# Rescheduling of the first layer's mix/relu chain, the weight split and the hidden-state split across engines in the two-layer cross-attention kernel

A Trainium2 kernel in raw Bass, reviewed for correctness before it was run.

## The reference

~~~python
import numpy as np
import jax
import jax.numpy as jnp
def _softmax(x, axis=-1):
    return jax.nn.softmax(x, axis=axis)
def _gelu(x):
    return jax.nn.gelu(x, approximate=True)
def _silu(x):
    return jax.nn.silu(x)
def _sigmoid(x):
    return jax.nn.sigmoid(x)
def _layernorm(x, axis=-1, eps=1e-05):
    m = jnp.mean(x, axis=axis, keepdims=True)
    v = jnp.var(x, axis=axis, keepdims=True)
    return (x - m) / jnp.sqrt(v + eps)
def _scatter_add(tgt, idx, src, axis=0):
    return tgt.at[idx].add(src)
def _segment_sum(src, seg, n):
    return jax.ops.segment_sum(src, seg, n)
kernel_name = 'mk_xattn_seq_d2_seqx_r8_39a634'
def setup_inputs(seed: int=0):
    np.random.seed(seed)
    _w = jnp.asarray
    def _rec_inputs():
        import jax
        import jax.numpy as jnp
        _rk = jax.random.key(seed)
        x = 7.22e-05 + 1 * jax.random.normal(jax.random.fold_in(_rk, 1), (16, 64, 256), jnp.float32)
        _lenS = 64 - jax.random.randint(jax.random.fold_in(_rk, 7), (16,), 0, max(1, 64 // 4) + 1, jnp.int32)
        _lenS2 = 64 - jax.random.randint(jax.random.fold_in(_rk, 8), (16,), 0, max(1, 64 // 4) + 1, jnp.int32)
        _ctx_2048P = jax.random.normal(jax.random.fold_in(_rk, 11), (16, 16, 256), jnp.float32)
        _ctx_2048c = jax.random.dirichlet(jax.random.fold_in(_rk, 511), 0.3 * jnp.ones((16,), jnp.float32), (16, 64))
        _ctx_2048t = jnp.einsum('bsk,bkd->bsd', _ctx_2048c, _ctx_2048P)
        _ctx_2048t = _ctx_2048t * jax.lax.rsqrt(jnp.mean(jnp.square(_ctx_2048t)) + 1e-12) * 0.953939
        ctx_2048 = 4.13588e-05 + 0.999923 * (_ctx_2048t + 0.3 * jax.random.normal(jax.random.fold_in(_rk, 611), (16, 64, 256), jnp.float32))
        _validS = jnp.arange(64)[None, :] < _lenS[:, None]
        _validS2 = jnp.arange(64)[None, :] < _lenS2[:, None]
        _causal = jnp.tril(jnp.ones((64, 64), dtype=bool))
        mask_BxS2_bf1 = jnp.ones((16, 64), dtype=bool)
        return (x, ctx_2048, mask_BxS2_bf1)
    x, ctx_2048, mask_BxS2_bf1 = _rec_inputs()
    def _L0_xattn_setup():
        import jax, jax.numpy as jnp
        import numpy as np
        B, C, N = (8, 64, 256)
        key = jax.random.key(seed)
        ks = jax.random.split(key, 7)
        s = 1.0 / np.sqrt(C)
        return {'x': jax.random.normal(ks[0], (B, C, N), dtype=jnp.float32), 'y': jax.random.normal(ks[1], (B, C, N), dtype=jnp.float32), 'w_qk': jax.random.normal(ks[2], (C, C), dtype=jnp.float32) * s, 'w_v': jax.random.normal(ks[3], (C, C), dtype=jnp.float32) * s, 'b_v': jax.random.normal(ks[4], (C,), dtype=jnp.float32) * s, 'w_t': jax.random.normal(ks[5], (C, C), dtype=jnp.float32) * s, 'b_t': jax.random.normal(ks[6], (C,), dtype=jnp.float32) * s}
    _L0_xattn_all = _L0_xattn_setup()
    _L0_xattn_in = {k: v for k, v in _L0_xattn_all.items() if k in ('w_qk', 'w_v', 'b_v', 'w_t', 'b_t')}
    del _L0_xattn_all
    def _L1_xattn_setup():
        import jax, jax.numpy as jnp
        import numpy as np
        D = 256
        H = 16
        HD = D // H
        INNER = 4 * D
        EPS = 1e-05
        def layer_norm(x, w, b):
            mu = jnp.mean(x, axis=-1, keepdims=True)
            var = jnp.mean(jnp.square(x - mu), axis=-1, keepdims=True)
            return (x - mu) * jax.lax.rsqrt(var + EPS) * w + b
        key = jax.random.key(seed)
        ks = jax.random.split(key, 12)
        B, LQ, LK = (4, 128, 256)
        std = 0.02
        inp = {'hidden_states': jax.random.normal(ks[0], (B, LQ, D), jnp.float32), 'encoder_hidden_states': jax.random.normal(ks[1], (B, LK, D), jnp.float32), 'encoder_attention_mask': jnp.ones((B, LK), dtype=bool), 'ln1_w': jnp.ones((D,), jnp.float32), 'ln1_b': jnp.zeros((D,), jnp.float32), 'q_w': jax.random.normal(ks[2], (D, D), jnp.float32) * std, 'q_b': jnp.zeros((D,), jnp.float32), 'k_w': jax.random.normal(ks[3], (D, D), jnp.float32) * std, 'k_b': jnp.zeros((D,), jnp.float32), 'v_w': jax.random.normal(ks[4], (D, D), jnp.float32) * std, 'v_b': jnp.zeros((D,), jnp.float32), 'cproj_w': jax.random.normal(ks[5], (D, D), jnp.float32) * std, 'cproj_b': jnp.zeros((D,), jnp.float32), 'ln2_w': jnp.ones((D,), jnp.float32), 'ln2_b': jnp.zeros((D,), jnp.float32), 'fc_w': jax.random.normal(ks[6], (D, INNER), jnp.float32) * std, 'fc_b': jnp.zeros((INNER,), jnp.float32), 'proj_w': jax.random.normal(ks[7], (INNER, D), jnp.float32) * std, 'proj_b': jnp.zeros((D,), jnp.float32)}
        return inp
    _L1_xattn_all = _L1_xattn_setup()
    _L1_xattn_in = {k: v for k, v in _L1_xattn_all.items() if k in ('ln1_w', 'ln1_b', 'q_w', 'q_b', 'k_w', 'k_b', 'v_w', 'v_b', 'cproj_w', 'cproj_b', 'ln2_w', 'ln2_b', 'fc_w', 'fc_b', 'proj_w', 'proj_b')}
    del _L1_xattn_all
    return {'x': x, 'ctx_2048': ctx_2048, 'mask_BxS2_bf1': mask_BxS2_bf1, 'L0_xattn_w_qk': _L0_xattn_in['w_qk'], 'L0_xattn_w_v': _L0_xattn_in['w_v'], 'L0_xattn_b_v': _L0_xattn_in['b_v'], 'L0_xattn_w_t': _L0_xattn_in['w_t'], 'L0_xattn_b_t': _L0_xattn_in['b_t'], 'L1_xattn_ln1_w': _L1_xattn_in['ln1_w'], 'L1_xattn_ln1_b': _L1_xattn_in['ln1_b'], 'L1_xattn_q_w': _L1_xattn_in['q_w'], 'L1_xattn_q_b': _L1_xattn_in['q_b'], 'L1_xattn_k_w': _L1_xattn_in['k_w'], 'L1_xattn_k_b': _L1_xattn_in['k_b'], 'L1_xattn_v_w': _L1_xattn_in['v_w'], 'L1_xattn_v_b': _L1_xattn_in['v_b'], 'L1_xattn_cproj_w': _L1_xattn_in['cproj_w'], 'L1_xattn_cproj_b': _L1_xattn_in['cproj_b'], 'L1_xattn_ln2_w': _L1_xattn_in['ln2_w'], 'L1_xattn_ln2_b': _L1_xattn_in['ln2_b'], 'L1_xattn_fc_w': _L1_xattn_in['fc_w'], 'L1_xattn_fc_b': _L1_xattn_in['fc_b'], 'L1_xattn_proj_w': _L1_xattn_in['proj_w'], 'L1_xattn_proj_b': _L1_xattn_in['proj_b']}
def reference(x, ctx_2048, mask_BxS2_bf1, L0_xattn_w_qk, L0_xattn_w_v, L0_xattn_b_v, L0_xattn_w_t, L0_xattn_b_t, L1_xattn_ln1_w, L1_xattn_ln1_b, L1_xattn_q_w, L1_xattn_q_b, L1_xattn_k_w, L1_xattn_k_b, L1_xattn_v_w, L1_xattn_v_b, L1_xattn_cproj_w, L1_xattn_cproj_b, L1_xattn_ln2_w, L1_xattn_ln2_b, L1_xattn_fc_w, L1_xattn_fc_b, L1_xattn_proj_w, L1_xattn_proj_b):
    import jax
    import jax.numpy as jnp
    def _L0_xattn_ref(x, y, w_qk, w_v, b_v, w_t, b_t):
        import jax, jax.numpy as jnp
        import numpy as np
        B, C, N = (8, 64, 256)
        x_q = jnp.einsum('oc,bcn->bno', w_qk, y)
        x_k = jnp.einsum('oc,bcn->bon', w_qk, x)
        x_v = jnp.einsum('oc,bcn->bon', w_v, x) + b_v[None, :, None]
        energy = jnp.einsum('bnc,bcm->bnm', x_q, x_k)
        attention = jax.nn.softmax(energy, axis=-1)
        attention = attention / (1e-07 + attention.sum(axis=1, keepdims=True))
        x_r = jnp.einsum('bcn,bnm->bcm', x_v, attention)
        x_r = jax.nn.relu(jnp.einsum('oc,bcn->bon', w_t, x - x_r) + b_t[None, :, None])
        return x + x_r
    def _L1_xattn_ref(hidden_states, encoder_hidden_states, encoder_attention_mask, ln1_w, ln1_b, q_w, q_b, k_w, k_b, v_w, v_b, cproj_w, cproj_b, ln2_w, ln2_b, fc_w, fc_b, proj_w, proj_b):
        import jax, jax.numpy as jnp
        import numpy as np
        D = 256
        H = 16
        HD = D // H
        INNER = 4 * D
        EPS = 1e-05
        def layer_norm(x, w, b):
            mu = jnp.mean(x, axis=-1, keepdims=True)
            var = jnp.mean(jnp.square(x - mu), axis=-1, keepdims=True)
            return (x - mu) * jax.lax.rsqrt(var + EPS) * w + b
        B, LQ, _ = hidden_states.shape
        LK = encoder_hidden_states.shape[1]
        residual = hidden_states
        x = layer_norm(hidden_states, ln1_w, ln1_b)
        q = (x @ q_w + q_b).reshape(B, LQ, H, HD).transpose(0, 2, 1, 3)
        k = (encoder_hidden_states @ k_w + k_b).reshape(B, LK, H, HD).transpose(0, 2, 1, 3)
        v = (encoder_hidden_states @ v_w + v_b).reshape(B, LK, H, HD).transpose(0, 2, 1, 3)
        scale = 1.0 / np.sqrt(HD).astype(np.float32)
        scores = jnp.einsum('bhqd,bhkd->bhqk', q, k) * scale
        mask = encoder_attention_mask[:, None, None, :]
        mask_value = jnp.finfo(scores.dtype).min
        scores = jnp.where(mask, scores, mask_value)
        attn = jax.nn.softmax(scores, axis=-1)
        out = jnp.einsum('bhqk,bhkd->bhqd', attn, v)
        out = out.transpose(0, 2, 1, 3).reshape(B, LQ, D)
        out = out @ cproj_w + cproj_b
        hidden = out + residual
        residual = hidden
        y = layer_norm(hidden, ln2_w, ln2_b)
        y = jax.nn.gelu(y @ fc_w + fc_b, approximate=True)
        y = y @ proj_w + proj_b
        return residual + y
    x = _L0_xattn_ref(x, ctx_2048, L0_xattn_w_qk, L0_xattn_w_v, L0_xattn_b_v, L0_xattn_w_t, L0_xattn_b_t)
    x = _L1_xattn_ref(x, ctx_2048, mask_BxS2_bf1, L1_xattn_ln1_w, L1_xattn_ln1_b, L1_xattn_q_w, L1_xattn_q_b, L1_xattn_k_w, L1_xattn_k_b, L1_xattn_v_w, L1_xattn_v_b, L1_xattn_cproj_w, L1_xattn_cproj_b, L1_xattn_ln2_w, L1_xattn_ln2_b, L1_xattn_fc_w, L1_xattn_fc_b, L1_xattn_proj_w, L1_xattn_proj_b)
    return x
_drawn_inputs = setup_inputs
def setup_inputs(seed=0):
    import zlib
    import numpy as np
    out = dict(_drawn_inputs(seed))
    spreads = {'L1_xattn_ln1_w': (1.0, 0.6),
     'L1_xattn_ln1_b': (0.0, 0.8),
     'L1_xattn_q_b': (0.0, 0.8),
     'L1_xattn_k_b': (0.0, 0.8),
     'L1_xattn_v_b': (0.0, 0.345),
     'L1_xattn_cproj_b': (0.0, 0.1),
     'L1_xattn_ln2_w': (1.0, 0.6),
     'L1_xattn_ln2_b': (0.0, 0.8),
     'L1_xattn_fc_b': (0.0, 0.282),
     'L1_xattn_proj_b': (0.0, 0.1)}
    factors = {'L1_xattn_q_w': 8.0, 'L1_xattn_k_w': 8.0}
    for name, (base, spread) in spreads.items():
        noise = np.random.default_rng([zlib.crc32(name.encode()), seed]).standard_normal(out[name].shape)
        drawn = base * np.exp(spread * noise) if base else spread * noise
        out[name] = jnp.asarray(drawn.astype(out[name].dtype))
    for name, factor in factors.items():
        out[name] = (out[name] * factor).astype(out[name].dtype)
    return out
~~~

## The kernel before

This version passed the check below.

Parts that the change does not touch are left out, as marked.

~~~python
from contextlib import ExitStack
import concourse.bass as bass
from concourse import mybir
F32 = mybir.dt.float32
F32R = mybir.dt.float32r
U8 = mybir.dt.uint8
ALU = mybir.AluOpType
ACT = mybir.ActivationFunctionType
AX = mybir.AxisListType
P = 128
BANK = 512
EXP_LN_SET = 6
FLOAT_MIN = -3.4028234663852886e38
LN_EPS = 1e-5
COLSUM_EPS = 1e-7
LN1_W, LN1_B, Q_B, K_B, V_B, LN2_W, LN2_B = range(0, 14, 2)
FC_B = 14
L0_BV, L0_BT = 22, 23
VEC_ROWS = 24
def xattn_two_layers(nc, A, out):
    B, C, D = A["x"].shape
    H = 16
    HD = D // H
    FF = A["L1_xattn_fc_w"].shape[1]
    N = B // 2
    HALVES = 2
    NH = N // HALVES
    TOK = NH * P
    G = D // P
    J = P // (2 * HD)
    HP = G * J
    M = FF // P
    SCALE = float(HD) ** -0.5
    W = 2 * BANK
    WPARTS = 2 * G * FF // W
    with ExitStack() as ctx:
        def sb(name, shape, dt=F32):
            return ctx.enter_context(nc.sbuf_tensor(name, shape, dt))
        def sem(name):
            return ctx.enter_context(nc.semaphore(name))
# ... lines 41 to 103 left out
        psum = ctx.enter_context(nc.psum_tensor("psum", [P, 8, BANK], F32))
        PROJ0, ENERGY, MIX, WTX, TURN, FILL = 0, 1, 3, 5, 6, 7
        MLP_BANKS = [4, 5, 4, 5]
        SETUP_WT, SETUP_GRAM, SETUP_WTV, SETUP_VEC0, SETUP_WTBV, SETUP_VEC = 6, 5, 3, 4, 4, 6
        PROBST, HEADS = 4, 6
# ... lines 109 to 121 left out
        S = {k: sem(k) for k in (
# ... lines 123 to 132 left out
        def bank(n):
            return psum[:, n, :]
        def halfbank(n, k):
            return psum[:, n, k * D:(k + 1) * D]
        def col(i):
# ... lines 138 to 140 left out
        LOADS = [(0, 1), (1, NH), (NH, N)]
# ... lines 142 to 147 left out
        AT = N + 1
        STEPS = range(-1, AT + N + 3)
        UNITS = [(kind, h, i) for h in range(HALVES) for kind in ("ctx", "keys", "values") for i in range(2)]
        FILL_E = {0: 1}
        FILL_A = {-1: 0, 1: 3, 2: 5, 4: 6, 6: 7, AT + 1: 10, AT + 2: 11}
        FILL_B = {0: 2, 1: 4, N: 8}
        FILL_C = {N: 9}
        UNITS_BEFORE = [8, 10]
        WARM_UP = 6
        SPLIT = {1: 0, 2: 1, 4: 2, 6: 3}
        MLP = {AT + 6.6: [("fc", 0), ("fc", 1)], AT + 7: [("fc", 2)], AT + 7.3: [("fc", 3)],
# ... lines 159 to 163 left out
        def load_vec(eng, layer, name, at, done):
# ... lines 165 to 168 left out
            else:
                dst, src = vec_rows[at:at + v.shape[0] // P, :], v.rearrange("(r p) -> r p", p=P)
            eng.dma_start(dst, src).then_inc(done, 16)
        def load_twice(eng, name, w, done):
            src = A["L0_xattn_" + name].rearrange("(o c) m -> o c m", o=1).broadcast_to([2, C, C])
            eng.dma_start(w[:], src).then_inc(done, 16)
        def load_weight(eng, name, w, s):
            eng.dma_start(w[:], A["L1_xattn_" + name].rearrange("(g p) n -> p g n", p=P)).then_inc(w_loaded[s], 16)
# ... lines 177 to 180 left out
        def _(sp):
            load_twice(sp, "w_t", wt0, wt_loaded)
            load_twice(sp, "w_v", wv0, wv0_loaded)
            load_pairs(sp, "x", rows, x_loaded, 0)
            load_pairs(sp, "x", rows, x_loaded, 1)
            load_weight(sp, "k_w", wk, "k")
            for name, at in (("ln1_w", LN1_W), ("ln1_b", LN1_B), ("q_b", Q_B), ("k_b", K_B), ("v_b", V_B),
                             ("ln2_w", LN2_W), ("ln2_b", LN2_B), ("fc_b", FC_B)):
                load_vec(sp, 1, name, at, vec_loaded)
            load_weight(sp, "v_w", wv, "v")
            load_pairs(sp, "ctx_2048", ys, y_loaded, 2)
            load_pairs(sp, "x", rows, x_loaded, 2)
            load_weight(sp, "q_w", wq, "q")
            load_weight(sp, "cproj_w", wc, "c")
            fc = A["L1_xattn_fc_w"].rearrange("(g p) n -> g p n", p=P)
            pj = A["L1_xattn_proj_w"].rearrange("(a m p) n -> a p m n", p=P, m=W // D)
            for c in range(WPARTS):
                wait(sp, "part_lo", 2 * c)
                if c < G:
                    sp.dma_start(wstage[:], fc[c]).then_inc(w_loaded["part"], 16)
                else:
                    sp.dma_start(wstage[:].rearrange("p (m n) -> p m n", n=D), pj[c - G]
                                 ).then_inc(w_loaded["part"], 16)
            for n in range(N):
                wait(sp, "out_ready", n + 1)
                sp.dma_start(pairs(out, n, n + 1), rows[:, n:n + 1, :]).then_inc(stored, 16)
            sp.wait_ge(stored, N * 16)
        @block.gpsimd
        def _(pool):
# ... lines 210 to 218 left out
            for e in range(2):
                src = A["mask_BxS2_bf1"].rearrange("(n e) k -> e n k", e=2)[e:e + 1].broadcast_to([C, N, C])
                pool.dma_start(mask8[e * C:(e + 1) * C, :, :], src).then_inc(w_loaded["mask"], 16)
            pool.wait_ge(zeros_ready, 3)
            def inverse_std(name, n):
                wait(pool, name + "_meanvar", n + 1)
                pool.tensor_scalar(vareps[:], mv[:, n % 2, 1:2], LN_EPS, 1.0, ALU.add,
                                   ALU.mult).then_inc(S[name + "_vareps"], 1)
                wait(pool, name + "_vareps", n + 1)
                wait(pool, name + "_normed", n - 1)
                pool.tensor_tensor(rstd[:, n % 2, :], vareps[:], half_power[:], ALU.pow).then_inc(S[name + "_rstd"], 1)
            def low_part(c, b):
                wait(pool, "part_hi", c + 1)
                hi, lo = (wfc, wpj)[c // G]
                if c < G:
                    hi, lo, src = (x[:, b * BANK:(b + 1) * BANK] for x in (hi[:, c, :], lo[:, c, :], wstage))
                else:
                    m = (c - G) * (W // D) + b * (BANK // D)
                    hi, lo = (x[:, m:m + BANK // D, :] for x in (hi, lo))
                    src = wstage[:, b * BANK:(b + 1) * BANK].rearrange("p (m n) -> p m n", n=D)
                pool.tensor_tensor(lo, src, hi.bitcast(F32), ALU.subtract).then_inc(S["part_lo"], 1)
            def residual(n):
                wait(pool, "relu_out", n + 1)
                pool.tensor_tensor(rows[:, n, :], rows[:, n, :], rout[:], ALU.add).then_inc(S["x1_ready"], 1)
            def first_norm(n):
                inverse_std("x1", n)
                if n == 0:
                    pool.wait_ge(w_loaded["cb"], 16)
                    pool.wait_ge(w_loaded["pb"], 16)
                wait(pool, "x1_normed", n + 1)
                pool.tensor_tensor(rows[:, n, :], rows[:, n, :], cproj_b[:], ALU.add).then_inc(S["x1_plus_bias"], 1)
            for t in STEPS:
                n = t
                if 0 <= n < N:
                    for e in range(2):
                        wait(pool, "rowsum_inv", 2 * n + e + 1)
                        wait(pool, "mixed", 2 * (n - 2) + e + 1)
                        for j in range(2):
                            pool.tensor_scalar(us[:, n % 2, e, j, :], uext[:, n % 2, j, e * C:e * C + P],
                                               rinv[:, n % 2, e, j:j + 1], 1.0, ALU.mult,
                                               ALU.mult).then_inc(S["scaled_u"], 1)
                if t in SPLIT:
                    low_part(SPLIT[t], 0)
                if 0 <= t - 2 < N - 1:
                    residual(t - 2)
                if t == 0:
                    for name, w, s in (("cproj_b", cproj_b, "cb"), ("proj_b", proj_b, "pb")):
                        src = A["L1_xattn_" + name].rearrange("(o d) -> o d", o=1).broadcast_to([P, D])
                        pool.dma_start(w[:], src).then_inc(w_loaded[s], 16)
                if 0 <= t - 2 < N - 1:
                    first_norm(t - 2)
                if t == N:
                    residual(N - 1)
                    first_norm(N - 1)
                if t in SPLIT:
                    low_part(SPLIT[t], 1)
                n = t - AT - 2
                if 0 <= n < N:
                    inverse_std("hid", n)
                    wait(pool, "hid_rstd", n + 1)
                    pool.tensor_scalar(shift[:, n % 2, :], mv[:, n % 2, 0:1], rstd[:, n % 2, :], -1.0, ALU.mult,
                                       ALU.mult).then_inc(S["hid_shift"], 1)
                n = t - AT - 3
                if 0 <= n < N:
                    wait(pool, "hid_hi", n + 1)
                    cols = slice(n * P, (n + 1) * P)
                    pool.tensor_tensor(hidT[1][:, :, cols], hidf[:], hidT[0][:, :, cols].bitcast(F32),
                                       ALU.subtract).then_inc(S["hid_lo"], 1)
                n = t - AT + 1
                if 0 <= n < N:
                    wait(pool, "probs_inv", n + 1)
                    heads = probs[:, n % 2, :].rearrange("p (h k) -> p h k", h=H)
                    pool.tensor_tensor(heads, heads, pinv[:, n % 2, :].unsqueeze(2).broadcast_to([P, H, C]),
                                       ALU.mult).then_inc(S["probs_ready"], 1)
                n = t - AT - 2
                if 0 <= n < N:
                    wait(pool, "hid_normed", n + 1)
                    pool.tensor_tensor(rows[:, n, :], rows[:, n, :], proj_b[:], ALU.add).then_inc(S["hid_plus_bias"], 1)
        def gelu(act, h, unit):
            k = M * h + unit[1]
# ... lines 299 to 303 left out
        def _(act):
            load_twice(act, "w_qk", wqk, wqk_loaded)
            load_pairs(act, "ctx_2048", ys, y_loaded, 0)
            load_pairs(act, "ctx_2048", ys, y_loaded, 1)
            def identity(dst, src, bias, scale, done):
                act.activation(dst, src, ACT.Identity, bias=bias, scale=scale).then_inc(S[done], 1)
            def fill(unit):
                kind, h, i = unit
# ... lines 312 to 323 left out
                if kind == "values":
# ... lines 325 to 328 left out
                    for e in range(2):
                        src = psum[e * C:(e + 1) * C, FILL, :].rearrange("p (a i b d) -> p a i b d", a=2, b=2, d=HD)
                        for b in range(2):
                            act.copy(vals[b * C:(b + 1) * C, n:n + 2, e, :, b * HD:(b + 1) * HD],
                                     src[:, :, :, b, :]).then_inc(S["values_ready"], 1)
            def energy_exp(n, e):
                wait(act, "energy_max", 2 * n + e + 1)
                wait(act, "mixed", 2 * (n - 2) + e + 1)
                for j in range(2):
                    act.activation(att[:, n % 2, e, j, :], halfbank(ENERGY + e, j), ACT.Exp,
                                   bias=nmax[:, n % 2, e, j:j + 1],
                                   accum_out=rsum[:, n % 2, e, j:j + 1]).then_inc(S["energy_exp"], 1)
            act.add_instruction(mybir.InstLoadActFuncSet(name=nc.get_next_instruction_name(),
                                                         act_func_set_id=EXP_LN_SET, ins=[], outs=[]))
            def mlp_units(at):
                for u in MLP.get(at, []):
                    if u[0] == "fc":
                        gelu(act, 0, u)
            def relu(n):
                wait(act, "relu_in", n + 1)
                wait(act, "x1_ready", n)
                if n == 0:
                    act.wait_ge(vec0_ready, 1)
                act.activation(rout[:], rin[:, n % 2, :], ACT.Relu, bias=col(L0_BT)).then_inc(S["relu_out"], 1)
            def norm_weight(n):
                wait(act, "x1_turned", n + 1)
# ... lines 355 to 357 left out
                for g in range(G):
                    identity(x1T[:, g, (n % NH) * P:(n % NH + 1) * P], psum[:, TURN, g * P:(g + 1) * P],
                             col(LN1_B + g), col(LN1_W + g), "x1t_ready")
            def queries_bias(h, g):
                wait(act, "queries_made", G * h + g + 1)
                identity(queries[:, g, h * TOK:(h + 1) * TOK], bank(FILL), col(Q_B + g), 1.0, "queries_ready")
            for t in STEPS:
                for u in units(FILL_E, t):
                    fill(u)
                if 0 <= t < N:
                    energy_exp(t, 0)
                if 0 <= t < N:
                    energy_exp(t, 1)
                if 0 <= t - 2 < N - 1:
                    relu(t - 2)
                for u in units(FILL_A, t):
                    fill(u)
                n = t - 1
                if 0 <= n < N:
                    wait(act, "mixed", 2 * n + 2)
                    for e in range(2):
                        act.activation(csln[e * C:(e + 1) * C, :],
                                       psum[(1 - e) * C:(2 - e) * C, MIX + n % 2, e * D:(e + 1) * D], ACT.Ln,
                                       bias=COLSUM_EPS).then_inc(S["colsum_ln"], 1)
                    wait(act, "colsum_ln", 2 * n + 2)
                    wait(act, "mix_normed", 2 * n)
                    act.activation(csinv[:], csln[:], ACT.Exp, scale=-1.0).then_inc(S["colsum_inv"], 1)
                for u in units(FILL_B, t):
                    fill(u)
# ... lines 387 to 392 left out
                if t == N:
                    relu(N - 1)
                for u in units(FILL_C, t):
                    fill(u)
# ... lines 397 to 402 left out
                if 0 <= n < N:
                    wait(act, "heads_made", n + 1)
                    for g in range(G):
                        identity(hdT[:, g, :], psum[:, HEADS, g * P:(g + 1) * P], col(V_B + g), 1.0, "heads_ready")
                mlp_units(t)
                n = t - AT - 3
                if 0 <= n < N:
                    wait(act, "hid_turned", n + 1)
                    wait(act, "hid_lo", n)
                    for g in range(G):
                        identity(hidf[:, g, :], psum[:, FILL, g * P:(g + 1) * P], col(LN2_B + g), col(LN2_W + g),
                                 "hidf_ready")
                n = t - AT + 1
                if 0 <= n < N:
                    wait(act, "scores_shifted", n + 1)
                    act.activation(probs[:, n % 2, :], probs[:, n % 2, :], ACT.Exp,
                                   scale=SCALE).then_inc(S["probs_exp"], 1)
                mlp_units(t + 0.3)
                n = t - AT
                if 0 <= n < N:
                    wait(act, "probs_turned", n + 1)
                    for k in range(2):
                        half = prT[:, k * HP // 2:(k + 1) * HP // 2, :]
                        act.copy(half.rearrange("p a t -> p (a t)"), bank(PROBST + k)).then_inc(S["probst_ready"], 1)
                if t == AT:
                    queries_bias(1, 1)
                n = t - AT - 2
                if 0 <= n < N:
                    wait(act, "hid_shift", n + 1)
                    wait(act, "hid_turned", n - 1)
                    act.activation(hn[:, n % 2, :], rows[:, n, :], ACT.Identity, bias=shift[:, n % 2, :],
                                   scale=rstd[:, n % 2, :]).then_inc(S["hid_normed"], 1)
                mlp_units(t + 0.6)
# ... lines 436 to 438 left out
        def _(dve):
# ... lines 440 to 446 left out
            def diagonal(dst, b, done):
                for e in range(2):
                    r = slice(e * C, (e + 1) * C)
                    dve.tensor_copy(dst[r, r], psum[r, b, 0:C]).then_inc(done, 1)
            dve.wait_ge(wt_turned, 1)
            diagonal(wtT, SETUP_WT, wt_ready)
            dve.wait_ge(gram_made, 1)
            diagonal(gram, SETUP_GRAM, gram_ready)
            dve.wait_ge(vec0_turned, 1)
            dve.tensor_copy(vec[:, L0_BV:VEC_ROWS], psum[:, SETUP_VEC0, 0:VEC_ROWS - L0_BV]).then_inc(vec0_ready, 1)
            dve.wait_ge(wtv_made, 1)
            diagonal(wtvT, SETUP_WTV, wtv_ready)
            dve.wait_ge(vec0_ready, 1)
            dve.tensor_scalar(bv_cols[:], ones[:], col(L0_BV), None, ALU.mult).then_inc(bv_ready, 1)
            def mean_var(name, n):
                dve.bn_stats(stats[:], rows[:, n, :]).then_inc(S[name + "_stats"], 1)
                wait(dve, name + "_stats", n + 1)
                dve.bn_aggr(mv[:, n % 2, :], stats[:]).then_inc(S[name + "_meanvar"], 1)
            def rowsum_inv(n, e):
                wait(dve, "energy_exp", 2 * (2 * n + e + 1))
                wait(dve, "scaled_u", 4 * (n - 1))
                dve.reciprocal(rinv[:, n % 2, e, :], rsum[:, n % 2, e, :]).then_inc(S["rowsum_inv"], 1)
            def mix_normed(n):
                wait(dve, "colsum_inv", n + 1)
                for e in range(2):
                    dve.tensor_tensor(mixn[e * C:(e + 1) * C, :],
                                      psum[e * C:(e + 1) * C, MIX + n % 2, e * D:(e + 1) * D],
                                      csinv[e * C:(e + 1) * C, :], ALU.mult).then_inc(S["mix_normed"], 1)
            def relu_in(n):
                wait(dve, "mix_normed", 2 * n + 2)
                wait(dve, "wtx_made", n + 1)
                wait(dve, "relu_out", n - 1)
                dve.tensor_tensor(rin[:, n % 2, :], halfbank(WTX, 0), mixn[:],
                                  ALU.subtract).then_inc(S["relu_in"], 1)
            def x1_norm(n):
                wait(dve, "x1_rstd", n + 1)
                wait(dve, "x1_turned", n - 1)
                dve.tensor_scalar(xn[:, n % 2, :], rows[:, n, :], mv[:, n % 2, 0:1], rstd[:, n % 2, :], ALU.subtract,
                                  ALU.mult).then_inc(S["x1_normed"], 1)
            def hidden(n):
                wait(dve, "attn_made", n + 1)
                wait(dve, "x1_plus_bias", n + 1)
                dve.tensor_tensor(rows[:, n, :], halfbank(HEADS, 0), rows[:, n, :],
                                  ALU.add).then_inc(S["hidden_ready"], 1)
            def hidden_mean_var(n):
                wait(dve, "hidden_ready", n + 1)
                mean_var("hid", n)
            def split_ff(h, m):
                k = M * h + m
# ... lines 496 to 499 left out
                dve.tensor_tensor(ff[1][:, m, :], act_ff[:, k % 2, :], ff[0][:, m, :].bitcast(F32),
                                  ALU.subtract).then_inc(S["ff_lo"], 1)
            def result(h, i):
                n = NH * h + i
                wait(dve, "mlp_made", n + 1)
                wait(dve, "hid_plus_bias", n + 1)
                dve.tensor_tensor(rows[:, n, :], halfbank(MLP_BANKS[i], 0), rows[:, n, :],
                                  ALU.add).then_inc(S["out_ready"], 1)
            def mlp_unit(h, unit):
                (split_ff if unit[0] == "fc" else result)(h, unit[1])
            for t in STEPS:
                n = t
                if 0 <= n < N:
                    for e in range(2):
                        wait(dve, "energy_made", 2 * n + e + 1)
                        wait(dve, "energy_exp", 2 * (2 * (n - 2) + e + 1))
                        dve.tensor_reduce(nmax[:, n % 2, e, :], bank(ENERGY + e).rearrange("p (j m) -> p j m", j=2),
                                          AX.X, ALU.max, negate=True).then_inc(S["energy_max"], 1)
                n = t + 1
                if 0 <= n < N:
                    wait(dve, "proj_made", n + 1)
                    dve.tensor_copy(gx[:, n % 2, :], halfbank(PROJ0, 0)).then_inc(S["proj_ready"], 1)
                    wait(dve, "scaled_u", 4 * (n - 1))
                    if n == 0:
                        dve.wait_ge(wtbv_made, 1)
                        dve.tensor_copy(wtbv[:], psum[:, SETUP_WTBV, 0:P]).then_inc(wtbv_ready, 1)
                        dve.wait_ge(wtbv_ready, 1)
                        dve.wait_ge(zeros_ready, 3)
                    dst = uext[:, n % 2, :, :].rearrange("p j (b c) -> p j b c", b=3)[:, :, 0:3:2, :]
                    dve.tensor_tensor(dst, halfbank(PROJ0, 1).rearrange("p (j b c) -> p j b c", j=2, b=2),
                                      wtbv[:].rearrange("p (b c) -> p b c", b=2).unsqueeze(1)
                                      .broadcast_to([P, 2, 2, C]), ALU.add).then_inc(S["proj_ready"], 1)
                if 0 <= t < N:
                    rowsum_inv(t, 0)
                if 0 <= t - 2 < N - 1:
                    mix_normed(t - 2)
                if 0 <= t < N:
                    rowsum_inv(t, 1)
                if 0 <= t - 2 < N - 1:
                    relu_in(t - 2)
                if 0 <= t - 3 < N - 2:
                    x1_norm(t - 3)
                if t == 0:
                    dve.wait_ge(vec_turned, 1)
                    dve.tensor_copy(vec[:, 0:L0_BV], psum[:, SETUP_VEC, 0:L0_BV]).then_inc(vec_ready, 1)
                    dve.wait_ge(parity_ready, 1)
                    dve.wait_ge(vec_ready, 1)
                    for g in range(G):
                        dve.tensor_scalar(keys_b[:, g, :], parity[:], col(K_B + g), None,
                                          ALU.mult).then_inc(keys_b_ready, 1)
                if t in SPLIT:
                    c = SPLIT[t]
                    dve.wait_ge(w_loaded["part"], 16 * (c + 1))
                    k = c % G
                    hi = wfc[0][:, k, :] if c < G else wpj[0][:, k * (W // D):(k + 1) * (W // D), :]
                    src = wstage[:] if c < G else wstage[:].rearrange("p (m n) -> p m n", n=D)
                    dve.tensor_copy(hi, src).then_inc(S["part_hi"], 1)
                if t == 5:
                    dve.wait_ge(w_loaded["mask"], 32)
                    dve.tensor_scalar(maskadd[:], mask8[:], -1.0, -FLOAT_MIN, ALU.add,
                                      ALU.mult).then_inc(mask_ready, 1)
                n = t - 2
                if 0 <= n < N - 1:
                    wait(dve, "x1_ready", n + 1)
                    mean_var("x1", n)
                if t == N:
                    x1_norm(N - 2)
                    mix_normed(N - 1)
                    relu_in(N - 1)
                if 0 <= t - AT - 2 < N:
                    hidden(t - AT - 2)
                n = t - AT + 1
                s = n % 2
                if 0 <= n < N:
                    def heads():
                        return probs[:, s, :].rearrange("p (h k) -> p h k", h=H)
                    wait(dve, "scores_made", n + 1)
# ... lines 577 to 585 left out
                    if t == N:
                        wait(dve, "x1_ready", N)
                        mean_var("x1", N - 1)
                    wait(dve, "scores_max", n + 1)
                    dve.tensor_tensor(heads(), heads(), smax[:].unsqueeze(2).broadcast_to([P, H, C]),
                                      ALU.subtract).then_inc(S["scores_shifted"], 1)
                    if t == N:
                        x1_norm(N - 1)
                if 0 <= t - AT - 2 < N:
                    hidden_mean_var(t - AT - 2)
                for u in MLP.get(t, []):
                    mlp_unit(0, u)
                n = t - AT - 3
                if 0 <= n < N:
                    wait(dve, "hidf_ready", 2 * n + 2)
                    dve.tensor_copy(hidT[0][:, :, n * P:(n + 1) * P], hidf[:]).then_inc(S["hid_hi"], 1)
                n = t - AT + 1
                if 0 <= n < N:
                    wait(dve, "probs_exp", n + 1)
                    dve.tensor_reduce(psums[:, s, :], heads(), AX.X, ALU.add).then_inc(S["probs_sum"], 1)
                    wait(dve, "probs_sum", n + 1)
                    wait(dve, "probs_ready", n - 1)
                    dve.reciprocal(pinv[:, s, :], psums[:, s, :]).then_inc(S["probs_inv"], 1)
                for u in MLP.get(t + 0.3, []) + MLP.get(t + 0.6, []):
                    mlp_unit(0, u)
            for m in range(M):
                mlp_unit(1, ("fc", m))
            for i in range(NH):
                mlp_unit(1, ("pj", i))
        @block.tensor
        def _(pe):
            def mm(dst, lhsT, rhs, start=True, stop=True):
                return pe.matmul(dst, lhsT, rhs, start=start, stop=stop)
            pe.wait_ge(ones_ready, 1)
            for _ in range(WARM_UP):
                mm(psum[:, ENERGY, 0:P], ones[:], ones[:])
            pe.wait_ge(ident_ready, 1)
            pe.wait_ge(wt_loaded, 16)
            for r in (slice(0, C), slice(C, P)):
                ins = mm(psum[r, SETUP_WT, 0:C], wt0[r, :], ident[r, r])
            ins.then_inc(wt_turned, 1)
            pe.wait_ge(wqk_loaded, 16)
            for r in (slice(0, C), slice(C, P)):
                ins = mm(psum[r, SETUP_GRAM, 0:C], wqk[r, :], wqk[r, :])
            ins.then_inc(gram_made, 1)
            pe.wait_ge(vec0_loaded, 2 * 16)
            pe.transpose(psum[:, SETUP_VEC0, 0:VEC_ROWS - L0_BV], vec0_rows[:],
                         ident[0:VEC_ROWS - L0_BV, 0:VEC_ROWS - L0_BV]).then_inc(vec0_turned, 1)
            pe.wait_ge(wv0_loaded, 16)
# ... lines 635 to 643 left out
            def fill(i):
# ... lines 645 to 656 left out
                if kind == "keys":
                    pe.wait_ge(w_loaded["k"], 16)
                    wait(pe, "ctx_ready", 2 * (h + 1))
                    for c in range(G):
                        ins = mm(bank(FILL), wk[:, c, k * P:(k + 1) * P], ctxT[:, c, :], c == 0, c == G - 1)
                    ins.then_inc(S["keys_made"], 1)
                if kind == "values":
                    pe.wait_ge(w_loaded["v"], 16)
                    for a in range(2):
                        tok = slice((2 * k + a) * P, (2 * k + a + 1) * P)
                        for c in range(G):
                            ins = mm(halfbank(FILL, a), ctxT[:, c, tok], wv[:, c, :], c == 0, c == G - 1)
                    ins.then_inc(S["values_made"], 1)
            def mlp_unit(h, unit):
                kind, i = unit
                if kind == "fc":
                    k = M * h + i
                    if k < 4:
                        wait(pe, "scores_masked", N)
                    wait(pe, "gelu_ready", k - 3)
                    wait(pe, "hid_lo", NH * (h + 1))
                    if k == 0:
                        wait(pe, "part_lo", 2 * WPARTS)
                    for c in range(G):
                        for a, b in ((0, 0), (0, 1), (1, 0)):
                            ins = mm(bank(k % 4), wfc[a][:, c, i * P:(i + 1) * P],
                                     hidT[b][:, c, h * TOK:(h + 1) * TOK], c == 0 and a + b == 0,
                                     c == G - 1 and (a, b) == (1, 0))
                    ins.then_inc(S["fc_made"], 1)
                else:
                    b0 = MLP_BANKS[i]
                    wait(pe, "probst_ready", 2 * N)
                    wait(pe, "out_ready", NH * h + i - 1)
                    for m in range(M):
                        if i == 0:
                            wait(pe, "ff_lo", M * h + m + 1)
                        for a, b in ((0, 0), (0, 1), (1, 0)):
                            ins = mm(halfbank(b0, 0), ff[a][:, m, i * P:(i + 1) * P], wpj[b][:, m, :],
                                     m == 0 and a + b == 0, m == M - 1 and (a, b) == (1, 0))
                    ins.then_inc(S["mlp_made"], 1)
            def wtx(n):
                wait(pe, "relu_in", n)
                mm(halfbank(WTX, 0), wtT[:], rows[:, n, :]).then_inc(S["wtx_made"], 1)
            def turn_x1(n):
                wait(pe, "x1_normed", n + 1)
                wait(pe, "x1t_ready", 2 * n)
                for g in range(G):
                    ins = pe.transpose(psum[:, TURN, g * P:(g + 1) * P], xn[:, n % 2, g * P:(g + 1) * P], ident[:])
                ins.then_inc(S["x1_turned"], 1)
            def make_queries(h, g):
# ... lines 707 to 712 left out
                for c in range(G):
                    ins = mm(bank(FILL), wq[:, c, g * P:(g + 1) * P], x1T[:, c, :], c == 0, c == G - 1)
                ins.then_inc(S["queries_made"], 1)
            for t in STEPS:
                n = t
                if 0 <= n < N:
                    for e in range(2):
                        wait(pe, "proj_ready", 2 * n + 1)
                        wait(pe, "energy_exp", 2 * (2 * (n - 1) + e + 1))
                        landed(pe, y_loaded, n)
                        r = slice(e * C, (e + 1) * C)
# ... lines 724 to 729 left out
                if 0 <= n < N:
# ... lines 731 to 733 left out
                    wait(pe, "proj_ready", 2 * n)
                    mm(halfbank(PROJ0, 0), gram[:], rows[:, n, :])
                    if n == 0:
                        pe.wait_ge(wtv_ready, 2)
                    for j in range(2):
                        ins = mm(psum[:, PROJ0, D + j * P:D + (j + 1) * P], rows[:, n, j * P:(j + 1) * P], wtvT[:])
                    ins.then_inc(S["proj_made"], 1)
                    if n == 0:
                        pe.wait_ge(bv_ready, 1)
                        mm(psum[:, SETUP_WTBV, 0:P], bv_cols[:], wtT[:]).then_inc(wtbv_made, 1)
                if t == 0:
                    pe.wait_ge(vec_loaded, 8 * 16)
                    pe.transpose(psum[:, SETUP_VEC, 0:L0_BV], vec_rows[:],
                                 ident[0:L0_BV, 0:L0_BV]).then_inc(vec_turned, 1)
                if 0 <= t - 2 < N - 1:
                    wtx(t - 2)
                if t in FILL_A:
                    fill(FILL_A[t])
                n = t - 1
                if 0 <= n < N:
                    for e in range(2):
                        wait(pe, "scaled_u", 2 * (2 * n + e + 1))
                        wait(pe, "mix_normed", 2 * (n - 1))
                        for j in range(2):
                            ins = mm(halfbank(MIX + n % 2, e), us[:, n % 2, e, j, :], att[:, n % 2, e, j, :], j == 0,
                                     j == 1)
                        ins.then_inc(S["mixed"], 1)
                if t == N:
                    wtx(N - 1)
                if t in FILL_B:
                    fill(FILL_B[t])
                if t == N - 1:
                    make_queries(0, 0)
                if 0 <= t - 3 < N - 2:
                    turn_x1(t - 3)
# ... lines 769 to 771 left out
                if 0 <= n < N:
                    if n == 0:
                        wait(pe, "energy_exp", 4 * N)
                        wait(pe, "mix_normed", 2 * (N - 1))
                    wait(pe, "queries_ready", G * (n // NH + 1))
                    wait(pe, "keys_ready", 4 * (n // NH + 1))
                    wait(pe, "scores_masked", n)
                    for g in range(G):
                        for e in range(2):
                            k = slice(n * P + e * C, n * P + (e + 1) * C)
                            for j in range(J):
                                r = slice(32 * j, 32 * (j + 1))
                                ins = mm(scores_ps[e * C:(e + 1) * C, j, g * P:(g + 1) * P], queries[r, g, k],
                                         keys[r, g, :, k])
                    ins.then_inc(S["scores_made"], 1)
# ... lines 787 to 808 left out
                if 0 <= n < N:
                    wait(pe, "hid_normed", n + 1)
                    wait(pe, "queries_ready", 2 * G)
                    wait(pe, "values_ready", 4 * 4)
                    wait(pe, "hidf_ready", 2 * n)
                    for g in range(G):
                        ins = pe.transpose(psum[:, FILL, g * P:(g + 1) * P], hn[:, n % 2, g * P:(g + 1) * P], ident[:])
# ... lines 816 to 819 left out
                if 0 <= n < N:
                    if n == 0:
                        wait(pe, "relu_in", N)
                    wait(pe, "probs_ready", n + 1)
                    wait(pe, "probst_ready", 2 * n)
# ... lines 825 to 843 left out
_OUT = ((16, 64, 256), "float32")
def kernel(**inputs):
# ... lines 846 to 851 left out
    for name, a in inputs.items():
# ... lines 853 to 856 left out
        aps[name] = nc.dram_tensor(f"in_{name}_dram", a.shape, _mybir.dt.from_np(a.dtype), kind="ExternalInput").ap()
    out = nc.dram_tensor("out_0_dram", _OUT[0], _mybir.dt.from_np(_np.dtype(_OUT[1])), kind="ExternalOutput").ap()
# ... lines 859 to 862 left out
~~~

## The change

The change moves the first layer's normalise, W_t product and relu input one step earlier on the vector and tensor engines, so that the relu and the residual add can open the next step. The low half of each fc/proj weight part becomes one Pool subtraction instead of two, with the `part_lo` counts adjusted. In the second layer the rounded high half of the normalised hidden state is written by the scalar engine instead of the vector engine. The attention residual add moves to the end of the step that produces it.

~~~diff
--- before.py
+++ after.py
@@ -194,9 +194,9 @@
             load_weight(sp, "cproj_w", wc, "c")
             fc = A["L1_xattn_fc_w"].rearrange("(g p) n -> g p n", p=P)
             pj = A["L1_xattn_proj_w"].rearrange("(a m p) n -> a p m n", p=P, m=W // D)
             for c in range(WPARTS):
-                wait(sp, "part_lo", 2 * c)
+                wait(sp, "part_lo", c)
                 if c < G:
                     sp.dma_start(wstage[:], fc[c]).then_inc(w_loaded["part"], 16)
                 else:
                     sp.dma_start(wstage[:].rearrange("p (m n) -> p m n", n=D), pj[c - G]
@@ -226,18 +226,8 @@
                                    ALU.mult).then_inc(S[name + "_vareps"], 1)
                 wait(pool, name + "_vareps", n + 1)
                 wait(pool, name + "_normed", n - 1)
                 pool.tensor_tensor(rstd[:, n % 2, :], vareps[:], half_power[:], ALU.pow).then_inc(S[name + "_rstd"], 1)
-            def low_part(c, b):
-                wait(pool, "part_hi", c + 1)
-                hi, lo = (wfc, wpj)[c // G]
-                if c < G:
-                    hi, lo, src = (x[:, b * BANK:(b + 1) * BANK] for x in (hi[:, c, :], lo[:, c, :], wstage))
-                else:
-                    m = (c - G) * (W // D) + b * (BANK // D)
-                    hi, lo = (x[:, m:m + BANK // D, :] for x in (hi, lo))
-                    src = wstage[:, b * BANK:(b + 1) * BANK].rearrange("p (m n) -> p m n", n=D)
-                pool.tensor_tensor(lo, src, hi.bitcast(F32), ALU.subtract).then_inc(S["part_lo"], 1)
             def residual(n):
                 wait(pool, "relu_out", n + 1)
                 pool.tensor_tensor(rows[:, n, :], rows[:, n, :], rout[:], ALU.add).then_inc(S["x1_ready"], 1)
             def first_norm(n):
@@ -247,8 +237,10 @@
                     pool.wait_ge(w_loaded["pb"], 16)
                 wait(pool, "x1_normed", n + 1)
                 pool.tensor_tensor(rows[:, n, :], rows[:, n, :], cproj_b[:], ALU.add).then_inc(S["x1_plus_bias"], 1)
             for t in STEPS:
+                if 0 <= t - 2 < N - 1:
+                    residual(t - 2)
                 n = t
                 if 0 <= n < N:
                     for e in range(2):
                         wait(pool, "rowsum_inv", 2 * n + e + 1)
@@ -256,12 +248,8 @@
                         for j in range(2):
                             pool.tensor_scalar(us[:, n % 2, e, j, :], uext[:, n % 2, j, e * C:e * C + P],
                                                rinv[:, n % 2, e, j:j + 1], 1.0, ALU.mult,
                                                ALU.mult).then_inc(S["scaled_u"], 1)
-                if t in SPLIT:
-                    low_part(SPLIT[t], 0)
-                if 0 <= t - 2 < N - 1:
-                    residual(t - 2)
                 if t == 0:
                     for name, w, s in (("cproj_b", cproj_b, "cb"), ("proj_b", proj_b, "pb")):
                         src = A["L1_xattn_" + name].rearrange("(o d) -> o d", o=1).broadcast_to([P, D])
                         pool.dma_start(w[:], src).then_inc(w_loaded[s], 16)
@@ -270,21 +258,27 @@
                 if t == N:
                     residual(N - 1)
                     first_norm(N - 1)
                 if t in SPLIT:
-                    low_part(SPLIT[t], 1)
+                    c = SPLIT[t]
+                    wait(pool, "part_hi", c + 1)
+                    hi, lo = (wfc, wpj)[c // G]
+                    k = c % G
+                    hi, lo = (x[:, k, :] if c < G else x[:, k * (W // D):(k + 1) * (W // D), :] for x in (hi, lo))
+                    src = wstage[:] if c < G else wstage[:].rearrange("p (m n) -> p m n", n=D)
+                    pool.tensor_tensor(lo, src, hi.bitcast(F32), ALU.subtract).then_inc(S["part_lo"], 1)
+                n = t - AT - 3
+                if 0 <= n < N:
+                    wait(pool, "hid_hi", n + 1)
+                    cols = slice(n * P, (n + 1) * P)
+                    pool.tensor_tensor(hidT[1][:, :, cols], hidf[:], hidT[0][:, :, cols].bitcast(F32),
+                                       ALU.subtract).then_inc(S["hid_lo"], 1)
                 n = t - AT - 2
                 if 0 <= n < N:
                     inverse_std("hid", n)
                     wait(pool, "hid_rstd", n + 1)
                     pool.tensor_scalar(shift[:, n % 2, :], mv[:, n % 2, 0:1], rstd[:, n % 2, :], -1.0, ALU.mult,
                                        ALU.mult).then_inc(S["hid_shift"], 1)
-                n = t - AT - 3
-                if 0 <= n < N:
-                    wait(pool, "hid_hi", n + 1)
-                    cols = slice(n * P, (n + 1) * P)
-                    pool.tensor_tensor(hidT[1][:, :, cols], hidf[:], hidT[0][:, :, cols].bitcast(F32),
-                                       ALU.subtract).then_inc(S["hid_lo"], 1)
                 n = t - AT + 1
                 if 0 <= n < N:
                     wait(pool, "probs_inv", n + 1)
                     heads = probs[:, n % 2, :].rearrange("p (h k) -> p h k", h=H)
@@ -365,12 +359,12 @@
                 for u in units(FILL_E, t):
                     fill(u)
                 if 0 <= t < N:
                     energy_exp(t, 0)
+                if 0 <= t - 2 < N - 1:
+                    relu(t - 2)
                 if 0 <= t < N:
                     energy_exp(t, 1)
-                if 0 <= t - 2 < N - 1:
-                    relu(t - 2)
                 for u in units(FILL_A, t):
                     fill(u)
                 n = t - 1
                 if 0 <= n < N:
@@ -411,8 +405,10 @@
                     wait(act, "hid_lo", n)
                     for g in range(G):
                         identity(hidf[:, g, :], psum[:, FILL, g * P:(g + 1) * P], col(LN2_B + g), col(LN2_W + g),
                                  "hidf_ready")
+                    wait(act, "hidf_ready", 2 * n + 2)
+                    act.copy(hidT[0][:, :, n * P:(n + 1) * P], hidf[:]).then_inc(S["hid_hi"], 1)
                 n = t - AT + 1
                 if 0 <= n < N:
                     wait(act, "scores_shifted", n + 1)
                     act.activation(probs[:, n % 2, :], probs[:, n % 2, :], ACT.Exp,
@@ -461,24 +457,8 @@
             def mean_var(name, n):
                 dve.bn_stats(stats[:], rows[:, n, :]).then_inc(S[name + "_stats"], 1)
                 wait(dve, name + "_stats", n + 1)
                 dve.bn_aggr(mv[:, n % 2, :], stats[:]).then_inc(S[name + "_meanvar"], 1)
-            def rowsum_inv(n, e):
-                wait(dve, "energy_exp", 2 * (2 * n + e + 1))
-                wait(dve, "scaled_u", 4 * (n - 1))
-                dve.reciprocal(rinv[:, n % 2, e, :], rsum[:, n % 2, e, :]).then_inc(S["rowsum_inv"], 1)
-            def mix_normed(n):
-                wait(dve, "colsum_inv", n + 1)
-                for e in range(2):
-                    dve.tensor_tensor(mixn[e * C:(e + 1) * C, :],
-                                      psum[e * C:(e + 1) * C, MIX + n % 2, e * D:(e + 1) * D],
-                                      csinv[e * C:(e + 1) * C, :], ALU.mult).then_inc(S["mix_normed"], 1)
-            def relu_in(n):
-                wait(dve, "mix_normed", 2 * n + 2)
-                wait(dve, "wtx_made", n + 1)
-                wait(dve, "relu_out", n - 1)
-                dve.tensor_tensor(rin[:, n % 2, :], halfbank(WTX, 0), mixn[:],
-                                  ALU.subtract).then_inc(S["relu_in"], 1)
             def x1_norm(n):
                 wait(dve, "x1_rstd", n + 1)
                 wait(dve, "x1_turned", n - 1)
                 dve.tensor_scalar(xn[:, n % 2, :], rows[:, n, :], mv[:, n % 2, 0:1], rstd[:, n % 2, :], ALU.subtract,
@@ -528,16 +508,14 @@
                     dst = uext[:, n % 2, :, :].rearrange("p j (b c) -> p j b c", b=3)[:, :, 0:3:2, :]
                     dve.tensor_tensor(dst, halfbank(PROJ0, 1).rearrange("p (j b c) -> p j b c", j=2, b=2),
                                       wtbv[:].rearrange("p (b c) -> p b c", b=2).unsqueeze(1)
                                       .broadcast_to([P, 2, 2, C]), ALU.add).then_inc(S["proj_ready"], 1)
-                if 0 <= t < N:
-                    rowsum_inv(t, 0)
-                if 0 <= t - 2 < N - 1:
-                    mix_normed(t - 2)
-                if 0 <= t < N:
-                    rowsum_inv(t, 1)
-                if 0 <= t - 2 < N - 1:
-                    relu_in(t - 2)
+                n = t
+                if 0 <= n < N:
+                    for e in range(2):
+                        wait(dve, "energy_exp", 2 * (2 * n + e + 1))
+                        wait(dve, "scaled_u", 4 * (n - 1))
+                        dve.reciprocal(rinv[:, n % 2, e, :], rsum[:, n % 2, e, :]).then_inc(S["rowsum_inv"], 1)
                 if 0 <= t - 3 < N - 2:
                     x1_norm(t - 3)
                 if t == 0:
                     dve.wait_ge(vec_turned, 1)
@@ -546,8 +524,12 @@
                     dve.wait_ge(vec_ready, 1)
                     for g in range(G):
                         dve.tensor_scalar(keys_b[:, g, :], parity[:], col(K_B + g), None,
                                           ALU.mult).then_inc(keys_b_ready, 1)
+                n = t - 2
+                if 0 <= n < N - 1:
+                    wait(dve, "x1_ready", n + 1)
+                    mean_var("x1", n)
                 if t in SPLIT:
                     c = SPLIT[t]
                     dve.wait_ge(w_loaded["part"], 16 * (c + 1))
                     k = c % G
@@ -557,18 +539,22 @@
                 if t == 5:
                     dve.wait_ge(w_loaded["mask"], 32)
                     dve.tensor_scalar(maskadd[:], mask8[:], -1.0, -FLOAT_MIN, ALU.add,
                                       ALU.mult).then_inc(mask_ready, 1)
-                n = t - 2
-                if 0 <= n < N - 1:
-                    wait(dve, "x1_ready", n + 1)
-                    mean_var("x1", n)
+                n = t - 1
+                if 0 <= n < N:
+                    wait(dve, "colsum_inv", n + 1)
+                    for e in range(2):
+                        dve.tensor_tensor(mixn[e * C:(e + 1) * C, :],
+                                          psum[e * C:(e + 1) * C, MIX + n % 2, e * D:(e + 1) * D],
+                                          csinv[e * C:(e + 1) * C, :], ALU.mult).then_inc(S["mix_normed"], 1)
+                    wait(dve, "mix_normed", 2 * n + 2)
+                    wait(dve, "wtx_made", n + 1)
+                    wait(dve, "relu_out", n - 1)
+                    dve.tensor_tensor(rin[:, n % 2, :], halfbank(WTX, 0), mixn[:],
+                                      ALU.subtract).then_inc(S["relu_in"], 1)
                 if t == N:
                     x1_norm(N - 2)
-                    mix_normed(N - 1)
-                    relu_in(N - 1)
-                if 0 <= t - AT - 2 < N:
-                    hidden(t - AT - 2)
                 n = t - AT + 1
                 s = n % 2
                 if 0 <= n < N:
                     def heads():
@@ -594,20 +580,20 @@
                 if 0 <= t - AT - 2 < N:
                     hidden_mean_var(t - AT - 2)
                 for u in MLP.get(t, []):
                     mlp_unit(0, u)
-                n = t - AT - 3
-                if 0 <= n < N:
-                    wait(dve, "hidf_ready", 2 * n + 2)
-                    dve.tensor_copy(hidT[0][:, :, n * P:(n + 1) * P], hidf[:]).then_inc(S["hid_hi"], 1)
                 n = t - AT + 1
                 if 0 <= n < N:
                     wait(dve, "probs_exp", n + 1)
                     dve.tensor_reduce(psums[:, s, :], heads(), AX.X, ALU.add).then_inc(S["probs_sum"], 1)
                     wait(dve, "probs_sum", n + 1)
                     wait(dve, "probs_ready", n - 1)
                     dve.reciprocal(pinv[:, s, :], psums[:, s, :]).then_inc(S["probs_inv"], 1)
-                for u in MLP.get(t + 0.3, []) + MLP.get(t + 0.6, []):
+                for u in MLP.get(t + 0.3, []):
+                    mlp_unit(0, u)
+                if 0 <= t - AT - 1 < N:
+                    hidden(t - AT - 1)
+                for u in MLP.get(t + 0.6, []):
                     mlp_unit(0, u)
             for m in range(M):
                 mlp_unit(1, ("fc", m))
             for i in range(NH):
@@ -675,9 +661,9 @@
                         wait(pe, "scores_masked", N)
                     wait(pe, "gelu_ready", k - 3)
                     wait(pe, "hid_lo", NH * (h + 1))
                     if k == 0:
-                        wait(pe, "part_lo", 2 * WPARTS)
+                        wait(pe, "part_lo", WPARTS)
                     for c in range(G):
                         for a, b in ((0, 0), (0, 1), (1, 0)):
                             ins = mm(bank(k % 4), wfc[a][:, c, i * P:(i + 1) * P],
                                      hidT[b][:, c, h * TOK:(h + 1) * TOK], c == 0 and a + b == 0,
@@ -693,11 +679,8 @@
                         for a, b in ((0, 0), (0, 1), (1, 0)):
                             ins = mm(halfbank(b0, 0), ff[a][:, m, i * P:(i + 1) * P], wpj[b][:, m, :],
                                      m == 0 and a + b == 0, m == M - 1 and (a, b) == (1, 0))
                     ins.then_inc(S["mlp_made"], 1)
-            def wtx(n):
-                wait(pe, "relu_in", n)
-                mm(halfbank(WTX, 0), wtT[:], rows[:, n, :]).then_inc(S["wtx_made"], 1)
             def turn_x1(n):
                 wait(pe, "x1_normed", n + 1)
                 wait(pe, "x1t_ready", 2 * n)
                 for g in range(G):
@@ -744,10 +727,8 @@
                 if t == 0:
                     pe.wait_ge(vec_loaded, 8 * 16)
                     pe.transpose(psum[:, SETUP_VEC, 0:L0_BV], vec_rows[:],
                                  ident[0:L0_BV, 0:L0_BV]).then_inc(vec_turned, 1)
-                if 0 <= t - 2 < N - 1:
-                    wtx(t - 2)
                 if t in FILL_A:
                     fill(FILL_A[t])
                 n = t - 1
                 if 0 <= n < N:
@@ -757,10 +738,10 @@
                         for j in range(2):
                             ins = mm(halfbank(MIX + n % 2, e), us[:, n % 2, e, j, :], att[:, n % 2, e, j, :], j == 0,
                                      j == 1)
                         ins.then_inc(S["mixed"], 1)
-                if t == N:
-                    wtx(N - 1)
+                    wait(pe, "relu_in", n)
+                    mm(halfbank(WTX, 0), wtT[:], rows[:, n, :]).then_inc(S["wtx_made"], 1)
                 if t in FILL_B:
                     fill(FILL_B[t])
                 if t == N - 1:
                     make_queries(0, 0)
~~~

## The check

The check is the build for the chip, then a run in the instruction-level simulator with its race detector on. The run must end, and the outputs must be finite and agree with the reference within bounds. The ways it can end:

A. it passes
B. a data race: two accesses to the same memory (SBUF, PSUM or DRAM) that nothing orders, a PSUM bank conflict among them
C. a semaphore race: a wait that different increments can meet, or an increment or clear that is not ordered with a wait and can change what the wait sees
D. deadlock or hang: instructions wait on each other for ever, whether the build finds the cycle, the simulator stops, or the run times out
E. NaN or inf turns up in an output or on the way
F. wrong values: finite, but they differ from the reference by more than the check allows
G. a read of memory that was never written or still holds another tile's data, or an access out of bounds
H. the build refuses the kernel: no space, an operand or instruction that the hardware rules do not allow, or a check of the builder such as low-precision accumulation
I. the chip stops the program with an error

## The review, before the run

Constants: N=8, AT=9, G=2, WPARTS=4, and steps run from -1 to 19.

**`part_lo` counts.** Pool now increments once per part, at t=1, 2, 4, 6. SP waits `wait(sp, "part_lo", c)`, so part c overwrites `wstage` only after part c-1 was subtracted. That subtraction waits `part_hi` c+1, so the DVE copy has been read too. PE waits `part_lo` 4, the total. Shapes agree: `x[:, k, :]` is 1024 wide for fc, and four groups of 256 for proj. At t=2 the low part sits behind `first_norm(0)`, which needs `x1_norm(0)` at DVE step 3. DVE needs part 2 only at step 4, so there is no cycle.

**Layer 0 chain, step t.**
- PE runs mix(t-1), then W_t(t-1) behind `wait(pe, "relu_in", n)`, which DVE met at step t-1.
- DVE runs `mix_normed`/`relu_in`(t-1) after `colsum_inv` t, which ACT produces in step t from mixed(t-1).
- ACT's `relu(t-2)` needs `relu_in`(t-2) from DVE step t-1, and `x1_ready` t-2, which is residual(t-3) at the start of Pool step t-1.
- Pool's `residual(t-2)` then needs only ACT's early step t.

The tightest loop is Pool `first_norm(t-2)`, which waits `x1_normed` from DVE step t+1. That sits behind `rowsum_inv(t+1)`, `energy_exp(t+1,1)` and `relu(t-1)`. This relu needs residual(t-2), which Pool issued earlier in the same step. The loop is open.

**Step N.** DVE does `mix_normed`/`relu_in`(7), then `x1_norm(6)`. Pool's `first_norm(6)` waits for that and then reaches `residual(7)`. ACT's `relu(7)` needs `relu_in` 8 and `x1_ready` 7. All can be met.

**Buffers and banks of layer 0.**
- MIX banks: PE waits `mix_normed` 2(n-1), so n-2 has been read.
- WTX bank 5: guarded by `relu_in` n. Its setup use as Gram is over before the first projection.
- `csinv`: guarded by `mix_normed` 2n. `rin`: by `relu_out` n-1. `rout`: by `x1_ready` n.
- Scores over bank 3 wait `mix_normed` 14, which is item 6, the last even one.
- PROBST on banks 4 and 5 waits `relu_in` 8.
- `rows[n]`: the residual follows relu, which follows `relu_in` and `wtx_made`, so the W_t read is over.

**`hid_hi` on ACT.** ACT waits `hidf_ready` 2n+2 before the copy, so its own read after write is ordered. Pool waits `hid_hi` n+1. PE waits `hid_lo` 4(h+1). `hidf` is rewritten only after `wait(act, "hid_lo", n)`. Only ACT increments `hid_hi`. The destination tile is unchanged and `lo` is still source minus `hi`, so the compensated product holds. Per the Trainium skill's "ScalarE: Activation LUTs", copy is among the cheap functions found in every table set.

**Lost DVE wait.** DVE no longer waits `hidf_ready`, which used to order `bn_aggr` into `mv[:, n % 2]` after Pool's shift(n-2) read. A second path remains. `hidden(n)` waits `attn_made` n+1, which should need `heads_ready`(n). ACT issues that at step AT+n+1, after `hid_normed`(n-2) at step AT+n, and that waited `hid_shift`. This also covers n=6 and 7, where no `probs_exp` wait helps.

**`hidden` earlier.** It runs for t=10..17, eight items, and `hidden_mean_var` runs for t=11..18. It waits `attn_made` and `x1_plus_bias`. Bank 6 is rewritten by the next heads, which must already have waited `hidden_ready`. This place deserves the least trust, because the tensor engine's attention-output lines are left out. If that product sat behind a 0.6 MLP unit needing a split from the same group, DVE would block ahead of the split. ACT's order (`heads_ready`, probs copy, then 0.6 units) suggests that the product is issued in the same step, ahead of the 0.6 units.

**Pool order in layer 1.** `hid_lo(t-AT-3)` now comes before `hid_shift(t-AT-2)`. ACT writes `hid_hi` before it waits for that shift, so there is no cycle. The last `hid_lo`, n=7, falls at t=19, inside the range.

**Numerics, bounds, build.** The arithmetic is the same, and there are no new tiles, dtypes or partition starts.

Chances: A 88%, B 4%, C 1%, D 4%, E 0.5%, F 1%, G 0.5%, H 1%, I 0%.
Forecast: A

## The result

The version passed the check.

## Which parts matter

Each of these was run through the same check:

- the change without its part at lines 369 to 480 (from `if 0 <= t < N:`) of the kernel before: deadlocked ("DeadlockException: Deadlock detected! / simulate(): machine quiescent with 17 timeline(s) still parked — deadlock: /   core 0 I-1085: parked on SemWait { wait: SyncWait { sync_type: semaphore, id: 177, ant_name: Some("probs_exp"), wait_mode: sem_ge_imm, wait_value: Some(6), wait_reg: None }, receive_overhead_ns: 7 }")

## Why

The build and the simulator run show that the accesses are ordered and the counts close. The lines below say how, and one run with a part left out bears on one of them.

**`hid_hi` changes producer.** The change deletes the vector engine's copy into `hidT[0]`. In its place it adds, on the scalar engine, `act.copy(hidT[0][:, :, n * P:(n + 1) * P], hidf[:]).then_inc(S["hid_hi"], 1)`. In the printed code this is then the only increment of `hid_hi`. It fires once for each n, and Pool waits n+1.

The run without lines 369 to 480 leaves that copy out while the vector engine's stays deleted, so `hid_hi` stays at 0. The numbers fit the reported wait:
- Pool reaches `wait(pool, "hid_hi", n + 1)` first at t = AT+3 = 12 with n = 0. In the changed order, `hid_shift` for item 1 comes after that wait in the same step, so it is never issued.
- The scalar engine at t = 12 issues the probs exponential for n = 4. Later in that step it waits `hid_shift` 2 for item 1. Its exponential for n = 5 comes after that, in t = 13.
- The vector engine at t = 13 has n = t-AT+1 = 5 and waits `probs_exp` 6, the value in the message.

So the vector engine waits for the scalar engine, which waits for Pool, which waits for an increment that no instruction makes.

The run without these lines also restores the old place of `relu(t - 2)` on the scalar engine. The vector engine still got to step 13, past all of layer 0. The relu order is therefore not what blocks that run, and layer 0 ends with either order.

**The copy's own input.** `hidf` is written by two `identity` calls just above. `wait(act, "hidf_ready", 2 * n + 2)` orders them before the copy. `wait(act, "hid_lo", n)` keeps the next item from overwriting `hidf` while Pool still subtracts from it. Without the first wait the copy would have no semaphore between it and its producer (not run).

**`part_lo` is rescaled in three places.** Pool now increments once per part, four times in all. SP waits `c` and PE waits `WPARTS`, which is 4. Had SP kept `2 * c`, it would wait for 2 before loading part 1, when only one part had been subtracted. Had PE kept `2 * WPARTS`, it would wait for 8. Either would stop the kernel (both not run).

**Layer 0 loops.** While t+1 is below N, Pool's `first_norm(t-2)` waits for `x1_normed` from vector step t+1. That step first needs `energy_exp(t+1, 1)`, which on the scalar engine follows `relu(t-1)`. This relu waits `x1_ready` t-1, given by `residual(t-2)`, which now stands at the head of Pool's step t, before `first_norm(t-2)`. PE's W_t product waits `relu_in` n, which the vector engine completed one step earlier, so bank WTX is free and no cycle forms.

**`mv` after the lost wait.** The vector engine no longer waits `hidf_ready`. One path that still protects `mv[:, n % 2]` goes through `wait(dve, "attn_made", n + 1)`, the scalar engine's heads step and its earlier wait on `hid_shift`. Part of it lies in lines left out, and the passing race detector is the evidence that some such path holds.

No run isolates the count changes, the layer 0 shift or the earlier `hidden(t - AT - 1)`. Nothing shown says whether the change is faster.

## On a chip

The pass leaves open whether a scalar-engine write into `hidT[0]`, whose declaration is left out, rounds on the chip as the vector engine's did; nothing shown settles this. It also gives no timing for the new order. That a copy works under whichever activation table is active rests on the Trainium skill's "ScalarE: Activation LUTs", which lists copy among the functions in every set.

## The review in hindsight

The forecast was right. The step that carried most weight is "Only ACT increments `hid_hi`", together with the matching waits on Pool and PE. The run with lines 369 to 480 left out fits this: by the trace above, the second layer stops for want of that increment.

The check "ACT writes `hid_hi` before it waits for that shift, so there is no cycle" was just as useful. In the run without the copy, by the trace above, Pool stops ahead of `hid_shift` and the scalar engine stops on `hid_shift`; the message itself shows the wait on `probs_exp` 6. The review had checked the link between Pool and the scalar engine in its sound form; it did not follow it on to `probs_exp`.

The `part_lo` recount was done at all three sites with real totals, and the layer 0 loop was traced with step numbers. The review put its least trust in the early `hidden`, whose tensor-engine side is partly left out, and it said so. The passing run supports its guess that the product is issued in time.

## What to carry to other kernels

When a copy moves from one engine to another, treat the removal and the new increment as one change: count who still raises the semaphore, then follow what each waiter would issue next in its own queue. The deadlock report may name a semaphore far from the missing one; here `probs_exp` was reported, while by the count above the missing increment was `hid_hi`. When two instructions become one, recompute the producer's total and every wait on it.
